# Reworked opening of the fused kernel (on-chip layout of the condition and bias, idle products, a longer-lived opening pool), earlier gate-weight loads, and a split last output layer

A Trainium2 kernel in Tile, reviewed for correctness before it was run.

## The reference

~~~python
import numpy as np
import jax
import jax.numpy as jnp
def _softmax(x, axis=-1):
    return jax.nn.softmax(x, axis=axis)
def _gelu(x):
    return jax.nn.gelu(x, approximate=True)
def _silu(x):
    return jax.nn.silu(x)
def _sigmoid(x):
    return jax.nn.sigmoid(x)
def _layernorm(x, axis=-1, eps=1e-05):
    m = jnp.mean(x, axis=axis, keepdims=True)
    v = jnp.var(x, axis=axis, keepdims=True)
    return (x - m) / jnp.sqrt(v + eps)
def _scatter_add(tgt, idx, src, axis=0):
    return tgt.at[idx].add(src)
def _segment_sum(src, seg, n):
    return jax.ops.segment_sum(src, seg, n)
kernel_name = 'mk_cond_resid_d4_seqx_r2_c4d35f'
def setup_inputs(seed: int=0):
    np.random.seed(seed)
    _w = jnp.asarray
    def _rec_inputs():
        import jax
        import jax.numpy as jnp
        _rk = jax.random.key(seed)
        x = -0.000125 + 0.9999 * jax.random.normal(jax.random.fold_in(_rk, 1), (16, 512, 512), jnp.float32)
        _lenS = 512 - jax.random.randint(jax.random.fold_in(_rk, 7), (16,), 0, max(1, 512 // 4) + 1, jnp.int32)
        _lenS2 = 512 - jax.random.randint(jax.random.fold_in(_rk, 8), (16,), 0, max(1, 512 // 4) + 1, jnp.int32)
        cond_1024 = 0.00782532 + 1.00527 * jax.random.normal(jax.random.fold_in(_rk, 11), (16, 512), jnp.float32)
        return (x, cond_1024)
    x, cond_1024 = _rec_inputs()
    def _L0_cond_setup():
        import jax, jax.numpy as jnp
        import numpy as np
        INV_SQRT2 = 0.7071067811865476
        key = jax.random.key(seed)
        k1, k2, k3, k4 = jax.random.split(key, 4)
        B, N, d = (8, 2048, 512)
        scale = 1.0 / np.sqrt(d)
        return {'v': jax.random.normal(k1, (B, N, d), dtype=jnp.float32), 'q_pool': jax.random.normal(k2, (B, d), dtype=jnp.float32), 'W1': jax.random.normal(k3, (d, d), dtype=jnp.float32) * scale, 'b1': jnp.zeros((d,), dtype=jnp.float32), 'W2': jax.random.normal(k4, (d, d), dtype=jnp.float32) * scale, 'b2': jnp.zeros((d,), dtype=jnp.float32)}
    _L0_cond_all = _L0_cond_setup()
    _L0_cond_in = {k: v for k, v in _L0_cond_all.items() if k in ('W1', 'b1', 'W2', 'b2')}
    del _L0_cond_all
    def _L1_cond_setup():
        import jax, jax.numpy as jnp
        import numpy as np
        import math
        N, T, D, H = (128, 256, 512, 512)
        key = jax.random.key(seed)
        k1, k2, k3, k4 = jax.random.split(key, 4)
        x = jax.random.normal(k1, (N, T, D), dtype=jnp.float32)
        h0 = jax.random.normal(k2, (N, H), dtype=jnp.float32)
        Wx = jax.random.normal(k3, (D, H), dtype=jnp.float32) / math.sqrt(D)
        Wh = jax.random.normal(k4, (H, H), dtype=jnp.float32) / math.sqrt(H)
        b = jnp.zeros((H,), dtype=jnp.float32)
        return {'x': x, 'h0': h0, 'Wx': Wx, 'Wh': Wh, 'b': b}
    _L1_cond_all = _L1_cond_setup()
    _L1_cond_in = {k: v for k, v in _L1_cond_all.items() if k in ('Wx', 'Wh', 'b')}
    del _L1_cond_all
    def _L2_cond_setup():
        import jax, jax.numpy as jnp
        import numpy as np
        EPS = 1e-08
        key = jax.random.key(seed)
        ks = jax.random.split(key, 8)
        B, S, D, H = (8, 1024, 512, 512)
        scale = 1.0 / np.sqrt(D)
        return {'input_seq': jax.random.normal(ks[0], (B, S, D), dtype=jnp.float32), 'initial_hidden': jax.random.normal(ks[1], (B, H), dtype=jnp.float32), 'W_f': jax.random.normal(ks[2], (H, D), dtype=jnp.float32) * scale, 'b_f': jnp.zeros((H,), dtype=jnp.float32), 'W_i': jax.random.normal(ks[3], (H, D), dtype=jnp.float32) * scale, 'b_i': jnp.zeros((H,), dtype=jnp.float32), 'W_h': jax.random.normal(ks[4], (H, D), dtype=jnp.float32) * scale, 'b_h': jnp.zeros((H,), dtype=jnp.float32)}
    _L2_cond_all = _L2_cond_setup()
    _L2_cond_in = {k: v for k, v in _L2_cond_all.items() if k in ('W_f', 'b_f', 'W_i', 'b_i', 'W_h', 'b_h')}
    del _L2_cond_all
    def _L3_cond_setup():
        import jax, jax.numpy as jnp
        import numpy as np
        B, T, D = (128, 32, 512)
        ADA, INTER, RANK = (512, 512, 8)
        LN_EPS = 1e-05
        def _layernorm(x, g, b):
            mu = jnp.mean(x, axis=-1, keepdims=True)
            var = jnp.var(x, axis=-1, keepdims=True)
            return (x - mu) * jax.lax.rsqrt(var + LN_EPS) * g + b
        key = jax.random.key(seed)
        ks = jax.random.split(key, 9)
        return {'x': jax.random.normal(ks[0], (B, T, D), dtype=jnp.float32), 'ada_emb': jax.random.normal(ks[1], (B, ADA), dtype=jnp.float32), 'base_layer': jax.random.normal(ks[2], (D, D), dtype=jnp.float32), 'w1': jax.random.normal(ks[3], (ADA, INTER), dtype=jnp.float32) * 0.02, 'b1': jnp.zeros((INTER,), dtype=jnp.float32), 'w2': jax.random.normal(ks[4], (INTER, 2 * D * RANK), dtype=jnp.float32) * 0.02, 'b2': jnp.zeros((2 * D * RANK,), dtype=jnp.float32), 'ln_g': jnp.ones((ADA,), dtype=jnp.float32), 'ln_b': jnp.zeros((ADA,), dtype=jnp.float32)}
    _L3_cond_all = _L3_cond_setup()
    _L3_cond_in = {k: v for k, v in _L3_cond_all.items() if k in ('base_layer', 'w1', 'b1', 'w2', 'b2', 'ln_g', 'ln_b')}
    del _L3_cond_all
    return {'x': x, 'cond_1024': cond_1024, 'L0_cond_W1': _L0_cond_in['W1'], 'L0_cond_b1': _L0_cond_in['b1'], 'L0_cond_W2': _L0_cond_in['W2'], 'L0_cond_b2': _L0_cond_in['b2'], 'L1_cond_Wx': _L1_cond_in['Wx'], 'L1_cond_Wh': _L1_cond_in['Wh'], 'L1_cond_b': _L1_cond_in['b'], 'L2_cond_W_f': _L2_cond_in['W_f'], 'L2_cond_b_f': _L2_cond_in['b_f'], 'L2_cond_W_i': _L2_cond_in['W_i'], 'L2_cond_b_i': _L2_cond_in['b_i'], 'L2_cond_W_h': _L2_cond_in['W_h'], 'L2_cond_b_h': _L2_cond_in['b_h'], 'L3_cond_base_layer': _L3_cond_in['base_layer'], 'L3_cond_w1': _L3_cond_in['w1'], 'L3_cond_b1': _L3_cond_in['b1'], 'L3_cond_w2': _L3_cond_in['w2'], 'L3_cond_b2': _L3_cond_in['b2'], 'L3_cond_ln_g': _L3_cond_in['ln_g'], 'L3_cond_ln_b': _L3_cond_in['ln_b']}
def reference(x, cond_1024, L0_cond_W1, L0_cond_b1, L0_cond_W2, L0_cond_b2, L1_cond_Wx, L1_cond_Wh, L1_cond_b, L2_cond_W_f, L2_cond_b_f, L2_cond_W_i, L2_cond_b_i, L2_cond_W_h, L2_cond_b_h, L3_cond_base_layer, L3_cond_w1, L3_cond_b1, L3_cond_w2, L3_cond_b2, L3_cond_ln_g, L3_cond_ln_b):
    import jax
    import jax.numpy as jnp
    def _L0_cond_ref(v, q_pool, W1, b1, W2, b2):
        import jax, jax.numpy as jnp
        import numpy as np
        INV_SQRT2 = 0.7071067811865476
        B, N, d = v.shape
        h = jax.nn.silu(q_pool @ W1.T + b1)
        gate = jax.nn.sigmoid(h @ W2.T + b2)[:, None, :]
        levels = int(np.log2(N))
        a = v
        details = []
        for _ in range(levels):
            e, o = (a[:, 0::2], a[:, 1::2])
            details.append((e - o) * INV_SQRT2)
            a = (e + o) * INV_SQRT2
        a = a * gate
        for dc in reversed(details):
            dc = dc * gate
            e = (a + dc) * INV_SQRT2
            o = (a - dc) * INV_SQRT2
            n = e.shape[1]
            a = jnp.stack([e, o], axis=2).reshape(B, 2 * n, d)
        return v + a
    def _L1_cond_ref(x, h0, Wx, Wh, b):
        import jax, jax.numpy as jnp
        import numpy as np
        import math
        N, T, D, H = (128, 256, 512, 512)
        xw = jnp.einsum('ntd,dh->nth', x, Wx) + b
        def step(h_prev, xw_t):
            h_next = jnp.tanh(xw_t + h_prev @ Wh)
            return (h_next, h_next)
        _, hs = jax.lax.scan(step, h0, jnp.swapaxes(xw, 0, 1))
        return jnp.swapaxes(hs, 0, 1)
    def _L2_cond_ref(input_seq, initial_hidden, W_f, b_f, W_i, b_i, W_h, b_h):
        import jax, jax.numpy as jnp
        import numpy as np
        EPS = 1e-08
        forget_gate = jax.nn.sigmoid(jnp.einsum('bsd,hd->bsh', input_seq, W_f) + b_f)
        input_gate = jax.nn.sigmoid(jnp.einsum('bsd,hd->bsh', input_seq, W_i) + b_i)
        gate_sum = forget_gate + input_gate + EPS
        forget_norm = forget_gate / gate_sum
        input_norm = input_gate / gate_sum
        candidate = jnp.einsum('bsd,hd->bsh', input_seq, W_h) + b_h
        new_info = input_norm * candidate
        log_ret = jnp.log(forget_norm + EPS)
        log_cumprod = jnp.cumsum(log_ret, axis=1)
        B, _, H = log_cumprod.shape
        padded = jnp.concatenate([jnp.zeros((B, 1, H), dtype=log_cumprod.dtype), log_cumprod], axis=1)
        scaling = jnp.exp(log_cumprod[:, -1:, :] - padded[:, :-1, :])
        hidden = jnp.cumsum(scaling * new_info, axis=1)
        hidden = hidden + jnp.exp(log_cumprod) * initial_hidden[:, None, :]
        return hidden
    def _L3_cond_ref(x, ada_emb, base_layer, w1, b1, w2, b2, ln_g, ln_b):
        import jax, jax.numpy as jnp
        import numpy as np
        B, T, D = (128, 32, 512)
        ADA, INTER, RANK = (512, 512, 8)
        LN_EPS = 1e-05
        def _layernorm(x, g, b):
            mu = jnp.mean(x, axis=-1, keepdims=True)
            var = jnp.var(x, axis=-1, keepdims=True)
            return (x - mu) * jax.lax.rsqrt(var + LN_EPS) * g + b
        b, t, d = x.shape
        ae = _layernorm(ada_emb, ln_g, ln_b)
        h = jax.nn.gelu(ae @ w1 + b1, approximate=False)
        xw = h @ w2 + b2
        x_a, x_b = jnp.split(xw, 2, axis=-1)
        x_a = x_a.reshape(b, d, RANK)
        x_b = x_b.reshape(b, d, RANK)
        layer = base_layer[None, :, :] + jnp.einsum('bdr,bkr->bdk', x_a, x_b)
        out = jnp.einsum('btc,bco->bto', x, layer)
        return x + out
    x = x + _L0_cond_ref(x, cond_1024, L0_cond_W1, L0_cond_b1, L0_cond_W2, L0_cond_b2)
    x = x + _L1_cond_ref(x, cond_1024, L1_cond_Wx, L1_cond_Wh, L1_cond_b)
    x = x + _L2_cond_ref(x, cond_1024, L2_cond_W_f, L2_cond_b_f, L2_cond_W_i, L2_cond_b_i, L2_cond_W_h, L2_cond_b_h)
    x = x + _L3_cond_ref(x, cond_1024, L3_cond_base_layer, L3_cond_w1, L3_cond_b1, L3_cond_w2, L3_cond_b2, L3_cond_ln_g, L3_cond_ln_b)
    return x
_drawn_inputs = setup_inputs
def setup_inputs(seed=0):
    import zlib
    import numpy as np
    out = dict(_drawn_inputs(seed))
    spreads = {'L0_cond_b1': (0.0, 0.8),
     'L0_cond_b2': (0.0, 0.8),
     'L1_cond_b': (0.0, 0.487),
     'L2_cond_b_f': (0.0, 0.8),
     'L2_cond_b_i': (0.0, 0.8),
     'L2_cond_b_h': (0.0, 0.8),
     'L3_cond_b1': (0.0, 0.507),
     'L3_cond_b2': (0.0, 0.1),
     'L3_cond_ln_g': (1.0, 0.6),
     'L3_cond_ln_b': (0.0, 0.8)}
    factors = {'L2_cond_W_f': 6.925, 'L2_cond_W_i': 7.051, 'L2_cond_W_h': 4.689}
    for name, (base, spread) in spreads.items():
        noise = np.random.default_rng([zlib.crc32(name.encode()), seed]).standard_normal(out[name].shape)
        drawn = base * np.exp(spread * noise) if base else spread * noise
        out[name] = jnp.asarray(drawn.astype(out[name].dtype))
    for name, factor in factors.items():
        out[name] = (out[name] * factor).astype(out[name].dtype)
    return out
~~~

## The kernel before

This version passed the check below.

~~~python
from contextlib import ExitStack
import concourse.bass as bass
import concourse.tile as tile
from concourse import mybir
from concourse.masks import make_identity
from concourse._compat import with_exitstack
F32 = mybir.dt.float32
BF16 = mybir.dt.bfloat16
AF = mybir.ActivationFunctionType
ALU = mybir.AluOpType
P = 128
B, S, D = 16, 512, 512
KC = D // P
R = 8
T = 8
NBLK = S // T
PAIRS = ((0, 5), (4, 1), (2, 7), (6, 3))
G = len(PAIRS)
PLACE = ((0, 0), (1, 0), (0, 1), (2, 0))
NBANK = 3
BP = 2 * B
HP = 3 * B
WIDE = 512
FIRST, MAIN = 32 // T, 128 // T + 1
SETS = [(slice(0, 16), slice(0, 32), KC - 1)]
SETS += [(slice(8, 16), slice(0, 64), j) for j in (0, 1)]
NSETS = len(SETS)
SETS += [(slice(b, b + 4), slice(0, 128), j) for b in (0, 4, 8, 12) for j in range(KC - 1) if b < 8 or j > 1]
SETS += [(slice(b, b + 4), slice(32, 160), KC - 1) for b in (0, 4, 8, 12)]
SETS += [(slice(b, b + 4), slice(64, 192), j) for b in (8, 12) for j in (0, 1)]
PARTS = [()] * FIRST + [(0, 2, 4)] * (MAIN - FIRST) + [(0, 2, 4, 6)] * (NBLK - MAIN - 1) + [(0, 2, 3, 4, 6)]
TE = 192
def made_before(b, j):
    return max(steps.stop for batches, steps, chunk in SETS if b in range(B)[batches] and chunk == j)
EPS = 1e-8
LN_EPS = 1e-5
NVEC = 8
(C_L0B1, C_L0B2, C_BF, C_BI, C_BH, C_L3B1, C_LNG, C_LNB) = range(NVEC)
@with_exitstack
def kernel_body(
    ctx: ExitStack,
    tc: tile.TileContext,
    xT: bass.AP,
    cond: bass.AP,
    condT: bass.AP,
    w1T: bass.AP,
    w2T: bass.AP,
    wx: bass.AP,
    wh: bass.AP,
    wfT: bass.AP,
    wiT: bass.AP,
    wcT: bass.AP,
    base: bass.AP,
    l3w1: bass.AP,
    l3w2: bass.AP,
    b2a: bass.AP,
    b2b: bass.AP,
    vecs: bass.AP,
    l1b: bass.AP,
    out: bass.AP,
):
    nc = tc.nc
    PSUM = bass.MemoryType.PSUM
    def chunks(w):
        return w.rearrange("(k p) n -> p k n", p=P)
    def col(which, j):
        return vec_sb[:, which * KC + j : which * KC + j + 1]
    keep = ctx.enter_context(tc.tile_pool(name="keep", bufs=1))
    vec_sb = keep.tile([P, NVEC * KC], F32)
    condT_sb = keep.tile([P, KC, B], F32)
    ident = keep.tile([P, P], F32)
    g2 = keep.tile([P, KC, B], F32)
    hT3 = keep.tile([P, KC, BP], F32)
    wf_sb = keep.tile([P, KC, D], F32)
    wi_sb = keep.tile([P, KC, D], F32)
    wc_sb = keep.tile([P, KC, D], F32)
    base_sb = keep.tile([P, KC, D], F32)
    dram = ctx.enter_context(tc.tile_pool(name="dram", bufs=1, space=bass.MemoryType.DRAM))
    early = dram.tile([B, 2, KC, P, TE], F32, name="early")
    bias_a = dram.tile([R, D], F32, name="bias_a")
    factor = [dram.tile([B, R, D], F32, name=f"factor_{i}") for i in range(2)]
    rnn = ExitStack()
    E = mybir.EngineType
    rnn.enter_context(tc.manual_schedule(engines={E.PE, E.Activation, E.DVE, E.SP}))
    rw = rnn.enter_context(tc.tile_pool(name="rw", bufs=1))
    xpool = rnn.enter_context(tc.tile_pool(name="xpool", bufs=3))
    apool = rnn.enter_context(tc.tile_pool(name="apool", bufs=2))
    w2pool = rnn.enter_context(tc.tile_pool(name="w2pool", bufs=1))
    wx_sb = rw.tile([P, KC, D], F32)
    wh_sb = rw.tile([P, KC, D], F32)
    b2a_raw = rw.tile([P, KC, BP], F32)
    h_out = [rw.tile([P, KC, HP], F32, name=f"h_out_{i}") for i in range(2 + G)]
    h_out = h_out[:2] * (G // 2) + h_out[2:]
    h0 = h_out[T - 1]
    aeT = rw.tile([P, KC, BP], F32)
    bias_sb = rw.tile([P, KC, BP], F32)
    def load_x(n, pool=xpool, tag="xb"):
        xb = pool.tile([P, KC, T, B], F32, tag=tag, name=f"xb_{n}", bufs=1)
        nc.sync.dma_start(
            out=xb.rearrange("p k t b -> p k (t b)"),
            in_=xT[:, n * T : (n + 1) * T, :].rearrange("(k p) t b -> p k (t b)", p=P),
        )
        return xb
    H = G // 2
    MOVES = (
        (slice(0, H), 0, slice(0, G, 2)),
        (slice(H, G), 0, slice(G, T, 2)),
        (slice(0, H), 1, slice(G + 1, T, 2)),
        (slice(H, G), 1, slice(1, G, 2)),
    )
    def gated(engine, x1, xb, i):
        to, odd, at = MOVES[i]
        gate = g2.unsqueeze(2).to_broadcast([P, KC, H, B])
        engine.tensor_tensor(x1[:, :, to, odd, :], xb[:, :, at, :], gate, ALU.mult)
    def new_x1(n):
        return xpool.tile([P, KC, G, 2, B], F32, tag="x1", name=f"x1_{n}")
    def tile_columns(w, j):
        return w.rearrange("p (c q f) -> p q c f", c=KC, f=BP)[:, j]
    def vector_of(which):
        return vec_sb[:, which * KC : (which + 1) * KC].unsqueeze(2).to_broadcast([P, KC, BP])
    ps_r = rnn.enter_context(tc.tile_pool(name="ps_r", bufs=2, space=PSUM))
    def begin(n, i, blank=None):
        bank = ps_r.tile([P, G, P], F32, tag=f"pre{i}", name=f"pre_{n}_{i}")
        n_place = sum(b == i for b, _ in PLACE)
        if blank is not None:
            for j in range(KC):
                nc.tensor.matmul(
                    bank[j * BP : (j + 1) * BP, :n_place, :],
                    blank[:, :BP],
                    blank[:, : n_place * P].rearrange("p (n f) -> p n f", n=n_place),
                    start=True,
                    stop=False,
                    skip_group_check=True,
                )
        nc.scalar.copy(
            bank[:, :n_place, :],
            bias_sb.rearrange("p c f -> p (c f)").unsqueeze(1).to_broadcast([P, n_place, P]),
        )
        return bank
    with tc.tile_pool(name="pre", bufs=1, side="right") as pre, tc.tile_pool(
        name="ps_pre", bufs=1, space=PSUM
    ) as ps_pre:
        w1_sb = pre.tile([P, KC, D], F32)
        w2_sb = pre.tile([P, KC, D], F32)
        cond_sb = pre.tile([B, D], F32)
        nc.sync.dma_start(out=cond_sb, in_=cond)
        nc.sync.dma_start(out=condT_sb, in_=chunks(condT))
        nc.sync.dma_start(out=vec_sb, in_=vecs)
        nc.sync.dma_start(out=w1_sb, in_=chunks(w1T))
        nc.sync.dma_start(out=w2_sb, in_=chunks(w2T))
        x0 = load_x(0, pre, "x0")
        nc.sync.dma_start(out=wx_sb, in_=chunks(wx))
        nc.sync.dma_start(out=wh_sb, in_=chunks(wh))
        x1 = load_x(1, pre, "x1")
        xb = load_x(2)
        for j in range(KC):
            nc.scalar.dma_start(
                out=bias_sb[j * BP : (j + 1) * BP],
                in_=l1b[:, j * BP : (j + 1) * BP]
                .rearrange("(o c) f -> o c f", o=1)
                .to_broadcast([BP, KC, BP]),
            )
        blank = pre.tile([P, 2 * P], BF16)
        nc.gpsimd.memset(blank, 0.0)
        nc.gpsimd.memset(h0, 0.0)
        nc.gpsimd.tensor_copy(h0[:, :, B : 2 * B], condT_sb)
        make_identity(nc, ident)
        for tile_ in (aeT, hT3, b2a_raw, *h_out[G - 2 : T - 1]):
            nc.gpsimd.memset(tile_, 0.0)
        stats = pre.tile([B, 6], F32)
        nc.vector.bn_stats(stats, cond_sb)
        mv = pre.tile([B, 2], F32)
        nc.vector.bn_aggr(mv, stats)
        var = pre.tile([B, 1], F32)
        nc.vector.tensor_scalar(var, mv[:, 1:2], LN_EPS, None, ALU.add)
        std = pre.tile([B, 1], F32)
        nc.scalar.activation(std, var, AF.Sqrt)
        rstd = pre.tile([B, 1], F32)
        nc.vector.reciprocal(rstd, std)
        xhat = pre.tile([B, D], F32)
        nc.vector.tensor_scalar(xhat, cond_sb, mv[:, 0:1], rstd, ALU.subtract, ALU.mult)
        banks = [[begin(n, i, blank) for i in range(NBANK)] for n in range(2)]
        def turned_layer(src, w_sb, which, name, between):
            ps = ps_pre.tile([P, P], F32, tag="pre", name=f"ps_{name}")
            for k in range(KC):
                for j in range(KC):
                    nc.tensor.matmul(
                        ps[j * BP : (j + 1) * BP, :],
                        src(k),
                        tile_columns(w_sb[:, k, :], j),
                        start=(k == 0),
                        stop=(k == KC - 1),
                        skip_group_check=True,
                    )
            between()
            z = pre.tile([P, KC, BP], F32, name=f"z_{name}")
            nc.vector.transpose(z, ps.rearrange("p (c f) -> p c f", c=KC))
            nc.vector.tensor_tensor(z, z, vector_of(which), ALU.add)
            gate = pre.tile([P, KC, BP], F32, name=f"gate_{name}")
            nc.scalar.activation(gate, z, AF.Sigmoid)
            return z, gate
        turned = ps_pre.tile([P, KC, B], F32, tag="ae", name="ae")
        def turn():
            for k in range(KC):
                nc.tensor.transpose(turned[:, k, :], xhat[:, k * P : (k + 1) * P], ident[:B, :B])
        def scale():
            for k in range(KC):
                nc.vector.tensor_scalar(
                    aeT[:, k, :B], turned[:, k, :], col(C_LNG, k), col(C_LNB, k), ALU.mult, ALU.add
                )
        z, gate = turned_layer(lambda k: h0[:, k, B:], w1_sb, C_L0B1, "hq", turn)
        hq = pre.tile([P, KC, BP], F32)
        nc.vector.tensor_tensor(hq, z, gate, ALU.mult)
        _, gate = turned_layer(lambda k: hq[:, k, :], w2_sb, C_L0B2, "g", scale)
        nc.vector.tensor_scalar(g2, gate[:, :, :B], 2.0, None, ALU.add)
        xs = [new_x1(0), new_x1(1)]
        for i in range(len(MOVES)):
            gated(nc.vector, xs[0], x0, i)
        for i in range(len(MOVES)):
            gated(nc.vector, xs[1], x1, i)
        nc.scalar.dma_start(out=b2a_raw[:, :, :R], in_=b2a)
    x2pool = ctx.enter_context(tc.tile_pool(name="x2pool", bufs=1, side="right"))
    x2 = x2pool.tile([P, KC, B, S], F32)
    ps_q = rnn.enter_context(tc.tile_pool(name="ps_q", bufs=1, space=PSUM))
    ps_p = rnn.enter_context(tc.tile_pool(name="ps_p", bufs=1, space=PSUM))
    LAYERS = [None] + [(which, r) for which in (1, 0) for r in range(R)]
    AHEAD = 3
    chunk_sb = []
    def load_chunk():
        m = len(chunk_sb)
        if m == KC * len(LAYERS):
            return
        i, k = divmod(m, KC)
        w = l3w2[LAYERS[i]] if i else l3w1
        chunk_sb.append(w2pool.tile([P, D], F32, tag="w2", name=f"w2_{i}_{k}", bufs=AHEAD))
        nc.sync.dma_start(out=chunk_sb[m], in_=w[k * P : (k + 1) * P, :])
    def layer_part(i, k):
        if k == 0:
            layer_part.ps = ps_p.tile([P, P], F32, tag="pf", name=f"pf_{i}")
            if i:
                which, r = LAYERS[i]
                layer_part.bias = w2pool.tile([P, P], F32, tag="b2", name=f"b2_{i}", bufs=2)
                for j in range(KC):
                    nc.sync.dma_start(
                        out=layer_part.bias[j * BP : (j + 1) * BP, :],
                        in_=(bias_a, b2b)[which][r : r + 1, j * P : (j + 1) * P].to_broadcast([BP, P]),
                    )
        columns, src = (straight, hT3) if i else (tile_columns, aeT)
        for j in range(KC):
            nc.tensor.matmul(
                layer_part.ps[j * BP : (j + 1) * BP, :],
                src[:, k, :],
                columns(chunk_sb[i * KC + k], j),
                start=(k == 0),
                stop=(k == KC - 1),
                skip_group_check=True,
            )
        load_chunk()
    def end_layer(i):
        ps = layer_part.ps
        got = w2pool.tile([P, P], F32, tag="got", name=f"got_{i}")
        if i:
            which, r = LAYERS[i]
            nc.vector.tensor_tensor(got, ps, layer_part.bias, ALU.add)
            for j in range(KC):
                nc.sync.dma_start(
                    out=factor[which][:, r, j * P : (j + 1) * P], in_=got[j * BP : j * BP + B, :]
                )
        else:
            z = got.rearrange("p (c f) -> p c f", c=KC)
            nc.vector.transpose(z, ps.rearrange("p (c f) -> p c f", c=KC))
            nc.vector.tensor_tensor(z, z, vector_of(C_L3B1), ALU.add)
            nc.scalar.activation(hT3[:, :, :B], z[:, :, :B], AF.Gelu)
    def turn_bias():
        turned = ps_q.tile([P, P], F32, tag="pg", name="b2a_turned")
        nc.tensor.transpose(turned, b2a_raw.rearrange("p k r -> p (k r)"), ident)
        got = w2pool.tile([P, WIDE], F32, tag="es", name="b2a_got")[:, :P]
        nc.vector.tensor_copy(got, turned)
        for c in range(KC):
            nc.sync.dma_start(out=bias_a[:, c * P : (c + 1) * P], in_=got[c * BP : c * BP + R, :])
    def straight(w, j):
        return w[:, j * P : (j + 1) * P]
    def accumulate(pre, g, j, lhsT, w):
        nc.tensor.matmul(
            pre[PLACE[g][0]][j * BP : (j + 1) * BP, PLACE[g][1], :],
            lhsT,
            tile_columns(w, j),
            start=False,
            stop=False,
            skip_group_check=True,
        )
    def inputs(n, i, pre):
        g, k = divmod(i, KC)
        for j in range(KC):
            accumulate(
                pre, g, j, xs[n][:, k, PAIRS[g][0] // 2].rearrange("p t b -> p (t b)"), wx_sb[:, k, :]
            )
    timed, urgent, pieces = {}, [], []
    def do_pieces(step):
        for jobs in (urgent, pieces):
            if jobs:
                jobs.pop(0)()
                break
        for job in timed.pop(step, ()):
            job()
    def early_gate(q, step):
        u, k = divmod(q, KC)
        number, which = divmod(u, 3)
        batches, steps, j = SETS[number]
        shape = dict(b=batches.stop - batches.start, t=steps.stop - steps.start)
        first = number < NSETS
        if k == 0:
            pool, tag = ((ps_q, "pg"), (ps_p, "pf"))[0 if first else (u - 3 * NSETS) % 2]
            early_gate.ps = pool.tile([P, WIDE], F32, tag=tag, name=f"pg_{u}")
            if which == 0:
                early_gate.tiles = [
                    w2pool.tile([P, WIDE], F32, tag=name, name=f"{name}_{number}")
                    for name in ("ef", "ei", "es")
                ]
        ps = early_gate.ps
        w = (wf_sb, wi_sb, wc_sb)[which]
        for c in range(KC):
            nc.tensor.matmul(
                ps[c * BP : (c + 1) * BP, :].rearrange("p (b t) -> p b t", **shape),
                w[:, k, j * P + c * BP : j * P + (c + 1) * BP],
                x2[:, k, batches, steps],
                start=(k == 0),
                stop=(k == KC - 1),
                skip_group_check=True,
            )
        if k < KC - 1:
            return
        f, i, s = early_gate.tiles
        halves = [slice(n * WIDE // 2, (n + 1) * WIDE // 2) for n in range(2)]
        def sigmoid(gate, bias):
            nc.scalar.activation(gate, ps, AF.Sigmoid, bias=col(bias, j))
        def store(which, got):
            nc.sync.dma_start(
                out=early[batches, which, j, :, steps].rearrange("b p t -> p b t"),
                in_=got.rearrange("p (b t) -> p b t", **shape),
            )
        def total(at):
            nc.vector.scalar_tensor_tensor(s[:, at], f[:, at], EPS, i[:, at], ALU.add, ALU.add)
        def invert(at):
            nc.vector.reciprocal(s[:, at], s[:, at])
        def normalize(which, at):
            got = (f, i)[which]
            nc.vector.tensor_tensor(got[:, at], got[:, at], s[:, at], ALU.mult)
            if at is halves[1]:
                store(which, got)
        def times_candidate(at):
            nc.vector.scalar_tensor_tensor(
                i[:, at], ps[:, at], col(C_BH, j), i[:, at], ALU.add, ALU.mult
            )
            if at is halves[1]:
                pieces.extend(lambda at=at: normalize(1, at) for at in halves)
        def end_input_gate():
            sigmoid(i, C_BI)
            early_gate.sums = [lambda at=at: total(at) for at in halves]
            pieces.extend(early_gate.sums)
            for n in range(8):
                at = slice(n * WIDE // 8, (n + 1) * WIDE // 8)
                pieces.append(lambda at=at: invert(at))
            pieces.extend(lambda at=at: normalize(0, at) for at in halves)
        if which == 0:
            timed.setdefault(step if first else step + 6, []).append(lambda: sigmoid(f, C_BF))
        elif which == 1:
            timed.setdefault(step, []).append(end_input_gate)
        else:
            assert not any(job in pieces for job in early_gate.sums)
            urgent.extend(lambda at=at: times_candidate(at) for at in halves)
    SHARE = [[(2 * s, 2 * s + 2) for s in range(T)] for _ in range(NBLK)]
    SHARE[0] = (0, 0), (0, 0), (0, 0), (0, 3), (3, 5), (5, 7), (7, 9), (9, 11)
    SHARE[1] = (0, 0), (0, 0), (0, 3), (3, 5), (5, 8), (8, 10), (10, 14), (14, 16)
    LATE = {0: (11, 14), 1: (14, 16)}
    for n in range(FIRST, MAIN):
        SHARE[n] = (0, 0), (0, 3), (0, 0), (3, 6), (0, 0), (6, 9), (9, 13), (13, 16)
    for n in range(MAIN, NBLK):
        SHARE[n] = (0, 0), (0, 4), (0, 0), (4, 8), (0, 0), (8, 12), (0, 0), (12, 16)
    LAYER_STEPS = [(4, 5, 6, 7)] + [(1, 3, 5, 7)] * (len(LAYERS) - 1)
    LAYER_STEPS += [()] * (NBLK - len(LAYERS))
    BEGINS = {T - 1: 0, 0: 1, 2: 2}
    pre, nxt = banks
    for i in range(KC):
        inputs(0, i, pre)
    for _ in range(AHEAD):
        load_chunk()
    h_prev = h0[:, :, B:]
    made = 0
    for n in range(NBLK):
        ahead = []
        if n + 2 < NBLK:
            xs.append(new_x1(n + 2))
        for s in range(T):
            odd = s % 2
            g = next(i for i, pair in enumerate(PAIRS) if s in pair)
            for k in range(KC):
                for j in range(KC):
                    accumulate(pre, g, j, h_prev[:, k, :], wh_sb[:, k, :])
            if n == 0 and s < G - 1:
                for k in range(KC):
                    inputs(0, (s + 1) * KC + k, pre)
            if n + 1 < NBLK:
                if n == 1 and s in LATE:
                    for i in range(*LATE[s]):
                        inputs(n, i, pre)
                for i in range(*SHARE[n][s]):
                    inputs(n + 1, i, nxt)
            if s in LAYER_STEPS[n]:
                layer_part(n, LAYER_STEPS[n].index(s))
            if s in PARTS[n]:
                early_gate(made, n * T + s)
                made += 1
            a = apool.tile([P, P], F32, tag="a", name=f"a_{n}_{s}")
            h = h_out[s]
            if odd:
                turned, h_prev = h[:, :, :BP], h[:, :, B:]
            else:
                turned, h_prev = h[:, :, B:], h[:, :, :BP]
            bank, place = PLACE[g]
            for c in range(KC):
                at = slice(c * BP, (c + 1) * BP)
                nc.scalar.activation(a[:, at], pre[bank][:, place, at], AF.Tanh)
                nc.vector.transpose(turned[:, c, :], a[:, at])
            if s == max(PAIRS[g]):
                t0, t1 = PAIRS[g]
                step = t1 - t0
                at = slice(n * T + t0, n * T + t1 + step // abs(step), step)
                nc.vector.tensor_tensor(
                    x2[:, :, :, at].rearrange("p k b t -> p k t b"),
                    xs[n][:, :, t0 // 2, :, :],
                    turned.rearrange("p k (t b) -> p k t b", t=2),
                    ALU.add,
                )
            elif n + 2 < NBLK:
                gated(nc.vector, xs[n + 2], xb, s)
                if s == G - 1 and n + 3 < NBLK:
                    xb = load_x(n + 3)
            if s in BEGINS:
                if s < T - 1 and 0 < n < NBLK - 1:
                    nxt.append(begin(n + 1, BEGINS[s]))
                elif s == T - 1 and n + 2 < NBLK:
                    ahead.append(begin(n + 2, BEGINS[s]))
            do_pieces(n * T + s)
        if n < len(LAYERS):
            end_layer(n)
        for i in (2 * n - 2, 2 * n - 1):
            if 0 <= i < 4 * KC:
                which, k = divmod(i, KC)
                w_sb, w = ((wf_sb, wfT), (wi_sb, wiT), (wc_sb, wcT), (base_sb, base))[which]
                nc.sync.dma_start(out=w_sb[:, k, :], in_=w[k * P : (k + 1) * P, :])
        if n == 2 * KC + 4:
            for k in range(KC):
                diag = base_sb[:, k, k * P : (k + 1) * P]
                nc.vector.scalar_tensor_tensor(diag, ident, 2.0, diag, ALU.mult, ALU.add)
        if n == 2:
            turn_bias()
        pre, nxt = nxt, ahead
    while urgent or pieces:
        do_pieces(S)
    rnn.close()
    x3pool = ctx.enter_context(tc.tile_pool(name="x3pool", bufs=2))
    work = ctx.enter_context(tc.tile_pool(name="work", bufs=2))
    zero = work.tile([P, 1], F32, bufs=1)
    nc.gpsimd.memset(zero, 0.0)
    zeros = zero.to_broadcast([P, S])
    layer = work.tile([P, KC, D], F32, bufs=1)
    ps_g = ctx.enter_context(tc.tile_pool(name="ps_g", bufs=1, space=PSUM))
    ps_o = ctx.enter_context(tc.tile_pool(name="ps_o", bufs=2, space=PSUM))
    def gate_unit(b, j, x3):
        ps = []
        te = made_before(b, j)
        for w_sb, tag, bufs in ((wf_sb, "pf", 1), (wi_sb, "pi", 1), (wc_sb, "pc", 2)):
            p = ps_g.tile([P, S], F32, tag=tag, name=f"{tag}_{b}_{j}", bufs=bufs)
            for k in range(KC):
                nc.tensor.matmul(
                    p[:, te:],
                    w_sb[:, k, j * P : (j + 1) * P],
                    x2[:, k, b, te:],
                    start=(k == 0),
                    stop=(k == KC - 1),
                )
            ps.append(p)
        pf, pi, pc = ps
        f = work.tile([P, S], F32, tag="f", name=f"f_{b}_{j}")
        i = work.tile([P, S], F32, tag="i", name=f"i_{b}_{j}")
        s = work.tile([P, S], F32, tag="s", name=f"s_{b}_{j}")
        old, new = slice(0, te), slice(te, S)
        for which, (gate, p, bias) in enumerate(((f, pf, C_BF), (i, pi, C_BI))):
            nc.sync.dma_start(out=gate[:, old], in_=early[b, which, j, :, old])
            nc.scalar.activation(gate[:, new], p[:, new], AF.Sigmoid, bias=col(bias, j))
        nc.vector.scalar_tensor_tensor(s[:, new], f[:, new], EPS, i[:, new], ALU.add, ALU.add)
        nc.vector.reciprocal(s[:, new], s[:, new])
        nc.vector.tensor_tensor(f[:, new], f[:, new], s[:, new], ALU.mult)
        nc.vector.tensor_scalar(f, f, EPS, None, ALU.add)
        nc.vector.tensor_tensor(i[:, new], i[:, new], s[:, new], ALU.mult)
        nc.vector.scalar_tensor_tensor(
            i[:, new], pc[:, new], col(C_BH, j), i[:, new], ALU.add, ALU.mult
        )
        nc.vector.tensor_tensor_scan(
            s[:, ::-1], f[:, ::-1], zeros, 1.0, ALU.mult, ALU.add
        )
        nc.vector.tensor_tensor(i, i, s, ALU.mult)
        nc.vector.tensor_tensor_scan(s, i, zeros, 0.0, ALU.add, ALU.add)
        nc.vector.tensor_tensor_scan(
            f, f, zeros, condT_sb[:, j, b : b + 1], ALU.mult, ALU.add
        )
        engine = nc.vector if (b, j) == (B - 1, KC - 1) else nc.gpsimd
        engine.tensor_tensor(s, s, f, ALU.add)
        engine.tensor_tensor(x3[:, j, :], s, x2[:, j, b, :], ALU.add)
    def load_layer(b):
        at = work.tile([P, P], F32, tag="at", name=f"at_{b}", bufs=1)
        bt = work.tile([P, D], F32, tag="bt", name=f"bt_{b}", bufs=1)
        for c in range(KC):
            rows = slice(c * BP, c * BP + R)
            nc.sync.dma_start(out=at[rows, :], in_=factor[0][b, :, c * P : (c + 1) * P])
            nc.sync.dma_start(out=bt[rows, :], in_=factor[1][b])
        return at, bt
    def make_layer(b, at, bt, layer):
        made = []
        for c in range(KC):
            pool, tag = ((ps_g, "pl"), (ps_o, "po"))[c // 2]
            pl = pool.tile([P, D], F32, tag=tag, name=f"pl_{b}_{c}", bufs=2)
            rows = slice(c * BP, c * BP + R)
            nc.tensor.matmul(pl, at[rows, :], bt[rows, :], start=True, stop=True)
            made.append(pl)
        for c, pl in enumerate(made):
            nc.vector.tensor_tensor(layer[:, c, :], pl, base_sb[:, c, :], ALU.add)
    def last_layer(b, x3, layer):
        for t in range(S // P):
            at = slice(t * P, (t + 1) * P)
            po = ps_o.tile([P, D], F32, tag="po", name=f"po_{b}_{t}")
            for k in range(KC):
                nc.tensor.matmul(
                    po, x3[:, k, at], layer[:, k, :], start=(k == 0), stop=(k == KC - 1)
                )
            osb = work.tile([P, D], F32, tag="osb", name=f"osb_{b}_{t}")
            nc.scalar.copy(osb, po)
            nc.sync.dma_start(out=out[b, at, :], in_=osb)
    pending = None
    for b in range(B):
        x3 = x3pool.tile([P, KC, S], F32, tag="x3", name=f"x3_{b}")
        end = b == B - 1
        if not end:
            factors = load_layer(b)
        for j in range(KC):
            gate_unit(b, j, x3)
            if j == (KC - 1 if end else 1) and pending is not None:
                last_layer(*pending)
            if j == 2 and not end:
                make_layer(b, *factors, layer)
            if j == KC - 1 and b == B - 2:
                make_layer(B - 1, *load_layer(B - 1), base_sb)
        pending = b, x3, base_sb if end else layer
    last_layer(*pending)
def kernel(**inputs):
    import numpy as _np
    import concourse.bacc as _bacc
    import concourse.tile as _tile
    from concourse import mybir as _mybir
    from concourse.bass_utils import run_bass_kernel_spmd as _run
    a = {k: _np.asarray(v) for k, v in inputs.items()}
    def columns(v):
        return v.reshape(KC, P).T
    vecs = [
        "L0_cond_b1", "L0_cond_b2", "L2_cond_b_f", "L2_cond_b_i", "L2_cond_b_h",
        "L3_cond_b1", "L3_cond_ln_g", "L3_cond_ln_b",
    ]
    b2 = a["L3_cond_b2"].reshape(2, D, R)
    laid = {
        "xT": a["x"].transpose(2, 1, 0),
        "cond": a["cond_1024"],
        "condT": a["cond_1024"].T,
        "w1T": a["L0_cond_W1"].T,
        "w2T": a["L0_cond_W2"].T,
        "wx": a["L1_cond_Wx"],
        "wh": a["L1_cond_Wh"],
        "wfT": a["L2_cond_W_f"].T,
        "wiT": a["L2_cond_W_i"].T,
        "wcT": a["L2_cond_W_h"].T,
        "base": a["L3_cond_base_layer"],
        "l3w1": a["L3_cond_w1"],
        "l3w2": a["L3_cond_w2"].reshape(D, 2, D, R).transpose(1, 3, 0, 2),
        "b2a": b2[0].reshape(KC, P, R).transpose(1, 0, 2),
        "b2b": b2[1].T,
        "vecs": _np.concatenate([columns(a[v]) for v in vecs], axis=1),
        "l1b": a["L1_cond_b"].reshape(KC, P),
    }
    nc = _bacc.Bacc("TRN2", target_bir_lowering=False, num_devices=1)
    arrays, args = {}, []
    for name, v in laid.items():
        v = _np.ascontiguousarray(v)
        arrays[f"in_{name}_dram"] = v
        args.append(
            nc.dram_tensor(
                f"in_{name}_dram", v.shape, _mybir.dt.from_np(v.dtype), kind="ExternalInput"
            ).ap()
        )
    args.append(
        nc.dram_tensor("out_0_dram", (B, S, D), _mybir.dt.float32, kind="ExternalOutput").ap()
    )
    with _tile.TileContext(nc) as tc:
        kernel_body(tc, *args)
    r = _run(nc, [arrays], core_ids=[0])
    return r.results[0]["out_0_dram"]
~~~

## The change

The change shortens the start of the kernel. The condition is transposed on the tensor engine instead of waiting for a second load, and the recurrence bias is spread by a small matmul. Zero products keep the tensor engine active, and part of the opening work moves into the first block.
To allow that, the opening SBUF pool stays open until the fourth step of block 0, and `x2` is created only then. Gate weights load one block earlier, and a small sigmoid after the Gelu brings the table switch forward. The final batch's output products for the first three chunks are issued before the last chunk is ready.

~~~diff
--- before.py
+++ after.py
@@ -31,8 +31,9 @@
 PARTS = [()] * FIRST + [(0, 2, 4)] * (MAIN - FIRST) + [(0, 2, 4, 6)] * (NBLK - MAIN - 1) + [(0, 2, 3, 4, 6)]
 TE = 192
 def made_before(b, j):
     return max(steps.stop for batches, steps, chunk in SETS if b in range(B)[batches] and chunk == j)
+IDLE = (3, 4, 1)
 EPS = 1e-8
 LN_EPS = 1e-5
 NVEC = 8
 (C_L0B1, C_L0B2, C_BF, C_BI, C_BH, C_L3B1, C_LNG, C_LNB) = range(NVEC)
@@ -136,38 +137,53 @@
             bank[:, :n_place, :],
             bias_sb.rearrange("p c f -> p (c f)").unsqueeze(1).to_broadcast([P, n_place, P]),
         )
         return bank
-    with tc.tile_pool(name="pre", bufs=1, side="right") as pre, tc.tile_pool(
-        name="ps_pre", bufs=1, space=PSUM
-    ) as ps_pre:
+    opening = ExitStack()
+    pre = opening.enter_context(tc.tile_pool(name="pre", bufs=1, side="right"))
+    with tc.tile_pool(name="ps_pre", bufs=1, space=PSUM) as ps_pre:
         w1_sb = pre.tile([P, KC, D], F32)
         w2_sb = pre.tile([P, KC, D], F32)
         cond_sb = pre.tile([B, D], F32)
         nc.sync.dma_start(out=cond_sb, in_=cond)
-        nc.sync.dma_start(out=condT_sb, in_=chunks(condT))
-        nc.sync.dma_start(out=vec_sb, in_=vecs)
         nc.sync.dma_start(out=w1_sb, in_=chunks(w1T))
+        nc.scalar.dma_start(out=vec_sb, in_=vecs)
+        bias_row = pre.tile([KC, P], F32)
+        nc.scalar.dma_start(out=bias_row, in_=l1b)
         nc.sync.dma_start(out=w2_sb, in_=chunks(w2T))
         x0 = load_x(0, pre, "x0")
-        nc.sync.dma_start(out=wx_sb, in_=chunks(wx))
-        nc.sync.dma_start(out=wh_sb, in_=chunks(wh))
+        for k in range(KC):
+            nc.sync.dma_start(out=wh_sb[:, k, :], in_=wh[k * P : (k + 1) * P, :])
+        for k in range(KC):
+            nc.sync.dma_start(out=wx_sb[:, k, :], in_=wx[k * P : (k + 1) * P, :])
         x1 = load_x(1, pre, "x1")
         xb = load_x(2)
-        for j in range(KC):
-            nc.scalar.dma_start(
-                out=bias_sb[j * BP : (j + 1) * BP],
-                in_=l1b[:, j * BP : (j + 1) * BP]
-                .rearrange("(o c) f -> o c f", o=1)
-                .to_broadcast([BP, KC, BP]),
-            )
-        blank = pre.tile([P, 2 * P], BF16)
+        blank = pre.tile([P, D], BF16)
         nc.gpsimd.memset(blank, 0.0)
+        make_identity(nc, ident)
         nc.gpsimd.memset(h0, 0.0)
-        nc.gpsimd.tensor_copy(h0[:, :, B : 2 * B], condT_sb)
-        make_identity(nc, ident)
+        ones = pre.tile([KC, BP], F32)
+        nc.gpsimd.memset(ones, 1.0)
+        bias_rows = pre.tile([KC, KC, P], F32)
+        nc.gpsimd.tensor_tensor(
+            bias_rows,
+            bias_row.unsqueeze(1).to_broadcast([KC, KC, P]),
+            ident[:KC, :KC].unsqueeze(2).to_broadcast([KC, KC, P]),
+            ALU.mult,
+        )
         for tile_ in (aeT, hT3, b2a_raw, *h_out[G - 2 : T - 1]):
             nc.gpsimd.memset(tile_, 0.0)
+        def idle_products(n):
+            ps = ps_pre.tile([P, D], F32, tag="pre", name="idle")
+            for _ in range(n):
+                nc.tensor.matmul(ps, blank[:, :P], blank, start=True, stop=True)
+        def turn(src, name):
+            turned = ps_pre.tile([P, KC, B], F32, tag="ae", name=name)
+            for k in range(KC):
+                nc.tensor.transpose(turned[:, k, :], src[:, k * P : (k + 1) * P], ident[:B, :B])
+            return turned
+        idle_products(IDLE[0])
+        nc.vector.tensor_copy(h0[:, :, B : 2 * B], turn(cond_sb, "cond_turned"))
         stats = pre.tile([B, 6], F32)
         nc.vector.bn_stats(stats, cond_sb)
         mv = pre.tile([B, 2], F32)
         nc.vector.bn_aggr(mv, stats)
@@ -178,9 +194,15 @@
         rstd = pre.tile([B, 1], F32)
         nc.vector.reciprocal(rstd, std)
         xhat = pre.tile([B, D], F32)
         nc.vector.tensor_scalar(xhat, cond_sb, mv[:, 0:1], rstd, ALU.subtract, ALU.mult)
-        banks = [[begin(n, i, blank) for i in range(NBANK)] for n in range(2)]
+        bias_ps = ps_pre.tile([P, KC, BP], F32, tag="ae", name="bias")
+        for j in range(KC):
+            at = slice(j * BP, (j + 1) * BP)
+            nc.tensor.matmul(
+                bias_ps[at], ones, bias_rows[:, :, at], start=True, stop=True, skip_group_check=True
+            )
+        nc.scalar.copy(bias_sb, bias_ps)
         def turned_layer(src, w_sb, which, name, between):
             ps = ps_pre.tile([P, P], F32, tag="pre", name=f"ps_{name}")
             for k in range(KC):
                 for j in range(KC):
@@ -198,30 +220,27 @@
             nc.vector.tensor_tensor(z, z, vector_of(which), ALU.add)
             gate = pre.tile([P, KC, BP], F32, name=f"gate_{name}")
             nc.scalar.activation(gate, z, AF.Sigmoid)
             return z, gate
-        turned = ps_pre.tile([P, KC, B], F32, tag="ae", name="ae")
-        def turn():
-            for k in range(KC):
-                nc.tensor.transpose(turned[:, k, :], xhat[:, k * P : (k + 1) * P], ident[:B, :B])
+        turned = []
+        def turn_xhat():
+            turned.append(turn(xhat, "xhat_turned"))
         def scale():
             for k in range(KC):
                 nc.vector.tensor_scalar(
-                    aeT[:, k, :B], turned[:, k, :], col(C_LNG, k), col(C_LNB, k), ALU.mult, ALU.add
+                    aeT[:, k, :B], turned[0][:, k, :], col(C_LNG, k), col(C_LNB, k), ALU.mult, ALU.add
                 )
-        z, gate = turned_layer(lambda k: h0[:, k, B:], w1_sb, C_L0B1, "hq", turn)
+        idle_products(IDLE[1])
+        z, gate = turned_layer(lambda k: h0[:, k, B:], w1_sb, C_L0B1, "hq", turn_xhat)
         hq = pre.tile([P, KC, BP], F32)
         nc.vector.tensor_tensor(hq, z, gate, ALU.mult)
+        banks = [[begin(n, i, blank) for i in range(NBANK)] for n in range(2)]
+        idle_products(IDLE[2])
         _, gate = turned_layer(lambda k: hq[:, k, :], w2_sb, C_L0B2, "g", scale)
         nc.vector.tensor_scalar(g2, gate[:, :, :B], 2.0, None, ALU.add)
         xs = [new_x1(0), new_x1(1)]
         for i in range(len(MOVES)):
             gated(nc.vector, xs[0], x0, i)
-        for i in range(len(MOVES)):
-            gated(nc.vector, xs[1], x1, i)
-        nc.scalar.dma_start(out=b2a_raw[:, :, :R], in_=b2a)
-    x2pool = ctx.enter_context(tc.tile_pool(name="x2pool", bufs=1, side="right"))
-    x2 = x2pool.tile([P, KC, B, S], F32)
     ps_q = rnn.enter_context(tc.tile_pool(name="ps_q", bufs=1, space=PSUM))
     ps_p = rnn.enter_context(tc.tile_pool(name="ps_p", bufs=1, space=PSUM))
     LAYERS = [None] + [(which, r) for which in (1, 0) for r in range(R)]
     AHEAD = 3
@@ -270,8 +289,9 @@
             z = got.rearrange("p (c f) -> p c f", c=KC)
             nc.vector.transpose(z, ps.rearrange("p (c f) -> p c f", c=KC))
             nc.vector.tensor_tensor(z, z, vector_of(C_L3B1), ALU.add)
             nc.scalar.activation(hT3[:, :, :B], z[:, :, :B], AF.Gelu)
+            nc.scalar.activation(z[:, 0, :1], z[:, 0, :1], AF.Sigmoid)
     def turn_bias():
         turned = ps_q.tile([P, P], F32, tag="pg", name="b2a_turned")
         nc.tensor.transpose(turned, b2a_raw.rearrange("p k r -> p (k r)"), ident)
         got = w2pool.tile([P, WIDE], F32, tag="es", name="b2a_got")[:, :P]
@@ -380,12 +400,12 @@
     LAYER_STEPS = [(4, 5, 6, 7)] + [(1, 3, 5, 7)] * (len(LAYERS) - 1)
     LAYER_STEPS += [()] * (NBLK - len(LAYERS))
     BEGINS = {T - 1: 0, 0: 1, 2: 2}
     pre, nxt = banks
-    for i in range(KC):
-        inputs(0, i, pre)
     for _ in range(AHEAD):
         load_chunk()
+    nc.sync.dma_start(out=b2a_raw[:, :, :R], in_=b2a)
+    nc.sync.dma_start(out=condT_sb, in_=chunks(condT))
     h_prev = h0[:, :, B:]
     made = 0
     for n in range(NBLK):
         ahead = []
@@ -397,10 +417,10 @@
             for k in range(KC):
                 for j in range(KC):
                     accumulate(pre, g, j, h_prev[:, k, :], wh_sb[:, k, :])
             if n == 0 and s < G - 1:
-                for k in range(KC):
-                    inputs(0, (s + 1) * KC + k, pre)
+                for i in range((s + (s > 0)) * KC, (s + 2) * KC):
+                    inputs(0, i, pre)
             if n + 1 < NBLK:
                 if n == 1 and s in LATE:
                     for i in range(*LATE[s]):
                         inputs(n, i, pre)
@@ -421,8 +441,14 @@
             for c in range(KC):
                 at = slice(c * BP, (c + 1) * BP)
                 nc.scalar.activation(a[:, at], pre[bank][:, place, at], AF.Tanh)
                 nc.vector.transpose(turned[:, c, :], a[:, at])
+            if n == 0 and s < G:
+                gated(nc.vector, xs[1], x1, (0, 2, 1, 3)[s])
+            if n == 0 and s == G - 1:
+                opening.close()
+                x2pool = ctx.enter_context(tc.tile_pool(name="x2pool", bufs=1, side="right"))
+                x2 = x2pool.tile([P, KC, B, S], F32)
             if s == max(PAIRS[g]):
                 t0, t1 = PAIRS[g]
                 step = t1 - t0
                 at = slice(n * T + t0, n * T + t1 + step // abs(step), step)
@@ -435,21 +461,20 @@
             elif n + 2 < NBLK:
                 gated(nc.vector, xs[n + 2], xb, s)
                 if s == G - 1 and n + 3 < NBLK:
                     xb = load_x(n + 3)
+            if s in (1, 5) and n < 2 * KC:
+                which, k = divmod(2 * n + s // 5, KC)
+                w_sb, w = ((wf_sb, wfT), (wi_sb, wiT), (wc_sb, wcT), (base_sb, base))[which]
+                nc.sync.dma_start(out=w_sb[:, k, :], in_=w[k * P : (k + 1) * P, :])
             if s in BEGINS:
                 if s < T - 1 and 0 < n < NBLK - 1:
                     nxt.append(begin(n + 1, BEGINS[s]))
                 elif s == T - 1 and n + 2 < NBLK:
                     ahead.append(begin(n + 2, BEGINS[s]))
             do_pieces(n * T + s)
         if n < len(LAYERS):
             end_layer(n)
-        for i in (2 * n - 2, 2 * n - 1):
-            if 0 <= i < 4 * KC:
-                which, k = divmod(i, KC)
-                w_sb, w = ((wf_sb, wfT), (wi_sb, wiT), (wc_sb, wcT), (base_sb, base))[which]
-                nc.sync.dma_start(out=w_sb[:, k, :], in_=w[k * P : (k + 1) * P, :])
         if n == 2 * KC + 4:
             for k in range(KC):
                 diag = base_sb[:, k, k * P : (k + 1) * P]
                 nc.vector.scalar_tensor_tensor(diag, ident, 2.0, diag, ALU.mult, ALU.add)
@@ -525,19 +550,22 @@
             nc.tensor.matmul(pl, at[rows, :], bt[rows, :], start=True, stop=True)
             made.append(pl)
         for c, pl in enumerate(made):
             nc.vector.tensor_tensor(layer[:, c, :], pl, base_sb[:, c, :], ALU.add)
+    def leave(b, t, po):
+        osb = work.tile([P, D], F32, tag="osb", name=f"osb_{b}_{t}")
+        nc.scalar.copy(osb, po)
+        nc.sync.dma_start(out=out[b, t * P : (t + 1) * P, :], in_=osb)
+    def output_part(po, t, x3, layer, ks):
+        for k in ks:
+            nc.tensor.matmul(
+                po, x3[:, k, t * P : (t + 1) * P], layer[:, k, :], start=(k == 0), stop=(k == KC - 1)
+            )
     def last_layer(b, x3, layer):
         for t in range(S // P):
-            at = slice(t * P, (t + 1) * P)
             po = ps_o.tile([P, D], F32, tag="po", name=f"po_{b}_{t}")
-            for k in range(KC):
-                nc.tensor.matmul(
-                    po, x3[:, k, at], layer[:, k, :], start=(k == 0), stop=(k == KC - 1)
-                )
-            osb = work.tile([P, D], F32, tag="osb", name=f"osb_{b}_{t}")
-            nc.scalar.copy(osb, po)
-            nc.sync.dma_start(out=out[b, at, :], in_=osb)
+            output_part(po, t, x3, layer, range(KC))
+            leave(b, t, po)
     pending = None
     for b in range(B):
         x3 = x3pool.tile([P, KC, S], F32, tag="x3", name=f"x3_{b}")
         end = b == B - 1
@@ -550,10 +578,18 @@
             if j == 2 and not end:
                 make_layer(b, *factors, layer)
             if j == KC - 1 and b == B - 2:
                 make_layer(B - 1, *load_layer(B - 1), base_sb)
-        pending = b, x3, base_sb if end else layer
-    last_layer(*pending)
+        pending = b, x3, layer
+    pos = [
+        pool.tile([P, D], F32, tag=tag, name=f"po_{B - 1}_{t}", bufs=2)
+        for t, (pool, tag) in enumerate(((ps_g, "pl"), (ps_g, "pl"), (ps_o, "po"), (ps_o, "po")))
+    ]
+    for t, po in enumerate(pos):
+        output_part(po, t, x3, base_sb, range(KC - 1))
+    for t, po in enumerate(pos):
+        output_part(po, t, x3, base_sb, (KC - 1,))
+        leave(B - 1, t, po)
 def kernel(**inputs):
     import numpy as _np
     import concourse.bacc as _bacc
     import concourse.tile as _tile
~~~

## The check

The check is the build for the chip, then a run in the instruction-level simulator with its race detector on. The run must end, and the outputs must be finite and agree with the reference within bounds. The ways it can end:

A. it passes
B. a data race: two accesses to the same memory (SBUF, PSUM or DRAM) that nothing orders, a PSUM bank conflict among them
C. a semaphore race: a wait that different increments can meet, or an increment or clear that is not ordered with a wait and can change what the wait sees
D. deadlock or hang: instructions wait on each other for ever, whether the build finds the cycle, the simulator stops, or the run times out
E. NaN or inf turns up in an output or on the way
F. wrong values: finite, but they differ from the reference by more than the check allows
G. a read of memory that was never written or still holds another tile's data, or an access out of bounds
H. the build refuses the kernel: no space, an operand or instruction that the hardware rules do not allow, or a check of the builder such as low-precision accumulation
I. the chip stops the program with an error

## The review, before the run

**Lifetime of the opening pool against `x2` (most exposed).**
- `opening.close()` runs at `n == 0 and s == G - 1`, that is at s=3. The first store into `x2` is at `s == max(PAIRS[g])`, whose values are 5, 4, 7, 6, so it comes at s=4.
- The last reader of a `pre` tile is `gated(nc.vector, xs[1], x1, (0, 2, 1, 3)[s])` at s=3, just above the close. Readers of `w1_sb`, `w2_sb`, `blank`, `bias_rows` and `x0` all come earlier.
- `early_gate` first touches `x2` in block 4, so the late binding is safe.
- On the right side `pre` is the only open pool when it closes. `ps_q` and `ps_p` are PSUM pools. The old code already closed left and PSUM pools under an open `x2pool`.
- Space: the left pools total about 78.5 KiB. With `pre` (about 26 KiB) that is about 105 KiB. With `x2` (128 KiB) it is the same total as before.

**`xs[1]` filled inside the loop.**
- The order 0, 2, 1, 3 completes pair slots 0 and 1 after s=1, and slots 2 and 3 after s=3.
- `SHARE[0]` reads `inputs(1, 0..2)` at s=3, which is g=0, slot 0: ready. At s=4 it reads i=3 (slot 0) and i=4 (g=1, slot 2): ready.
- The `x1` tag has three buffers, first written in the order `xs[0]`, `xs[1]`, `xs[2]`. `xs[3]` takes a slot only in block 1.

**`inputs(0, …)`.** `range((s + (s > 0)) * KC, (s + 2) * KC)` gives 0–7, 8–11, 12–15. All 16 occur once, and each group is complete before its tanh.

**PSUM slots in `ps_pre`.**
- Six `ps_r` banks plus `pre` and `ae` make 8. An idle tile of [128, 512] fp32 is exactly one bank.
- `pre` order: idle, idle, `ps_hq`, idle, `ps_g`. The third idle waits for the DVE transpose of `ps_hq`, which is earlier in code.
- `ae` order: `cond_turned` (DVE copy), `bias` (ACT copy), `xhat_turned` (`scale`). Every release precedes the next first write.
- Following PE, ACT and DVE in program order gives no cycle. PE's transpose of `xhat` waits for `nc.scalar.copy(bias_sb, bias_ps)`. ACT's earlier Sqrt waits for DVE, and among these engines DVE waits only for the condition transpose.
- The idle results are never read, and `blank` is zeroed first. The repeated name `"idle"` carries an explicit tag; this is a small builder doubt.

**Accumulation bits.** `begin(..., blank)` still issues a `start=True` product per quadrant before the ACT bias copy. The Trainium skill's "PSUM — Partial Sum Buffer" says ACT writes do not change the written bits, so the blank products set them and later `start=False` products add. The idle products clear bits only in their own bank.

**Bias layout.** `bias_rows[q,k,p] = bias_row[q,p] * ident[q,k]`. With `ones` as stationary operand, partition 32j+m gets `l1b[k, 32j+f]`, exactly the old broadcast load. The operands have K=4 and M=32, with output starts 0/32/64/96. The kernel already uses those column positions, and contractions as short as 8.

**`h0`.** GpSimd zeroes it, then DVE writes columns B:2B from the transposed condition. `h0[:, k, B:]` reads only initialised columns. The fp32 transpose is the one already used for `xhat`.

**Weight loads.** `divmod(2 * n + s // 5, KC)` for n=0..7 covers 0–15 once. `wf` is complete in block 1, `wi` in block 3 and `wc` in block 5. Their first uses are in blocks 4, 5 and 6. `base_sb` is complete in block 7 and its diagonal changes in block 12. Overwriting `which` and `k` there hurts nothing later in the step.

**SP queue.** `b2a_raw` waits for its GpSimd memset. `condT_sb` is now read only by the final scans.

**Dummy sigmoid.** It follows the Gelu on ACT and overwrites an element already consumed. `got` is fully written.

**Last batch.**
- `pos` uses two `pl` and two `po` slots, within the existing 8 banks.
- Each group sits in its own bank: start at k=0, stop at k=3, copy afterwards.
- `last_layer` for batch 14 still runs at j=3. `base_sb` holds batch 15's layer.

Least trusted: closing `pre` inside the manually ordered loop and reusing its bytes for `x2`. The order of reads and writes holds.

A 87%, B 2%, C 1%, D 3%, E 1%, F 2%, G 2%, H 2%, I 0%.

Forecast: A

## The result

The version passed the check. It also gave the right result on a Trainium2 chip.

## Which parts matter

Each of these was run through the same check:

- the change without its part at lines 447 to 555 (from `for i in (2 * n - 2, 2 * n - 1):`) of the kernel before: passed the check

## Why

The version passed the check and gave the right result on a chip. Each slip named below is read from the code and was not run.

**Opening pool and `x2`.** Step 3 of block 0 issues the last reader of an opening tile, `gated(nc.vector, xs[1], x1, (0, 2, 1, 3)[s])`. The lines under it then run `opening.close()` and create `x2`. The values of `max(PAIRS[g])` are 5, 4, 7 and 6, so the first `x2` store comes at step 4. The bytes are shared in turn: about 78 KiB on the left, then about 30 KiB of opening tiles or 128 KiB of `x2`. Creating `x2` while the opening pool was still open would need about 236 KiB, with about 208 KiB usable.

**Names that are rebound.** `pre, nxt = banks` takes the name `pre` away from the pool while that pool is still open. This is harmless, because no `pre.tile` call follows and the pool is closed through `opening`. The loop likewise rebinds `turned`, but `scale` has already read `turned[0]`.

**`xs[1]` against its readers.** The moves complete slots 0 and 1 at step 1, and slots 2 and 3 at step 3. `SHARE[0]` reads slot 0 at step 3 and first reads slot 2 at step 4, with `i = 4`. Within a step the products come before the move in the code. Shifting the share `(3, 5)` to step 3 would therefore read half of slot 2 before anything wrote it.

**Input products of block 0.** `range((s + (s > 0)) * KC, (s + 2) * KC)` gives 0–7, 8–11 and 12–15. Without the `(s > 0)` term, steps 1 and 2 would each repeat four `inputs` calls, and the sums would be finite but wrong.

**PSUM.** Six `ps_r` banks plus tags `pre` and `ae` make eight. On `ae`, the DVE copy into `h0`, the ACT copy into `bias_sb` and `scale` each read a tile before the next write in code order, or end the chain. The idle tile fills the `pre` bank, so its `start=True` clears no `ps_r` bank, and no sum is open in the `pre` bank when it runs. Moving `banks` later is safe because `begin(n, i, blank)` still sets the bits before the bias copy. All of these products also follow the copy that fills `bias_sb`.

**Bias layout.** Multiplying by `ident[:KC, :KC]` leaves one nonzero row for each chunk `k`. The product with `ones` then puts `l1b[k, 32j+f]` on all 32 rows of quadrant j, as the old broadcast load did.

**Gate weights.** `2 * n + s // 5` covers 0–15 once over blocks 0–7, ahead of first uses in blocks 4, 5 and 6 and of the diagonal update in block 12. In the run without the part at lines 447 to 555, the late loads and the old last layer come back while the early loads stay. It passed, so loading the weights twice together with the undivided last layer also passes the check.

**Last batch.** The four `pos` tiles lie in four banks, so a `start=True` in one leaves the other open groups alone.

No run leaves out any of the opening changes, so their safety rests on the pass and this reading. The error margin and any gain in speed are not shown.

## On a chip

A run on a Trainium2 chip gave the right result, so correctness there has been observed. What stays open is time: the Trainium skill's page "TensorE: Matmul & The Clock Gate" ties the array's clock to its recent activity, and nothing shown measures whether the products counted in `IDLE` keep it fast.

## The review in hindsight

The forecast was right. The deciding step was to fix the last opening read at step 3 and the first `x2` store at step 4, and then to follow the PSUM tags tile by tile in code order. The doubt about the repeated name `"idle"` is settled by the build, which accepted it.

One figure is off. The review gives the opening pool as "about 26 KiB", while its tiles add up to about 30 KiB: two weights 16, `x0` and `x1` 4, `cond_sb`, `xhat` and `bias_rows` 6, `blank` 1, the z and gate tiles with `hq` 2.5, and small ones. The conclusion stands, since the larger total still comes after the close, with `x2`.

The review also passed over `pre, nxt = banks`, which now rebinds the pool's name while the pool is open. That needed a line of its own: `opening.close()` does not go through the name, and no later `pre.tile` call exists.

## What to carry to other kernels

When a pool is kept open longer, list the last read of each of its tiles and the first write of whatever takes its bytes. Check that the close falls between them, and that no name the pool went by is rebound and used again. When setup work moves into a loop, write out the index ranges trip by trip, and compare the step that fills each slice with the step that first reads it. When products are added to PSUM only to keep the engine busy, check that their start flag clears a bank in which no sum is open and that they write over no result still to be read.
